# A change to a kernel

A Trainium2 kernel in raw Bass. Each change is traced through the code before it is run; then its result is given, and at the end why.

## The inputs

From the reference program:

~~~python
kernel_name = 'mk_conv_seq_d1_conv_nhwc512_ba675f'
_drawn_inputs = setup_inputs
def setup_inputs(seed: int = 0):
    np.random.seed(seed)
    _w = jnp.asarray
    def _rec_inputs():
        import jax
        import jax.numpy as jnp
        _gk = jax.random.key(seed)
        x = 7.22e-05 + 1 * jax.random.normal(jax.random.fold_in(_gk, 1), (16, 32, 32, 512), jnp.float32)
        return x
    x = _rec_inputs()
    def _L0_conv_setup():
        import jax, jax.numpy as jnp
        import numpy as np
        GROUPS = 32
        EPS = 1e-05
        HEAD_DIM = 64
        def group_norm(x, gamma, beta):
            B, L, C = x.shape
            g = x.reshape(B, L, GROUPS, C // GROUPS)
            mean = g.mean(axis=(1, 3), keepdims=True)
            var = g.var(axis=(1, 3), keepdims=True)
            g = (g - mean) * jax.lax.rsqrt(var + EPS)
            return g.reshape(B, L, C) * gamma + beta
        key = jax.random.key(seed)
        ks = jax.random.split(key, 4)
        B, H, W, C = (16, 32, 32, 512)
        x = jax.random.normal(ks[0], (B, H, W, C), dtype=jnp.float32)
        timesteps = jax.random.randint(ks[1], (B,), 0, 1000)
        gamma = jnp.ones((C,), jnp.float32)
        beta = jnp.zeros((C,), jnp.float32)
        w_qkv = jax.random.normal(ks[2], (C, 3 * C), dtype=jnp.float32) * (1.0 / np.sqrt(C))
        b_qkv = jnp.zeros((3 * C,), jnp.float32)
        w_out = jax.random.normal(ks[3], (C, C), dtype=jnp.float32) * (1.0 / np.sqrt(C))
        b_out = jnp.zeros((C,), jnp.float32)
        return {'x': x, 'timesteps': timesteps, 'gamma': gamma, 'beta': beta, 'w_qkv': w_qkv, 'b_qkv': b_qkv, 'w_out': w_out, 'b_out': b_out}
    _L0_conv_all = _L0_conv_setup()
    _L0_conv_in = {k: v for k, v in _L0_conv_all.items() if k in ('timesteps', 'gamma', 'beta', 'w_qkv', 'b_qkv', 'w_out', 'b_out', )}
    del _L0_conv_all
    return {
        "x": x,
        "L0_conv_timesteps": _L0_conv_in["timesteps"],
        "L0_conv_gamma": _L0_conv_in["gamma"],
        "L0_conv_beta": _L0_conv_in["beta"],
        "L0_conv_w_qkv": _L0_conv_in["w_qkv"],
        "L0_conv_b_qkv": _L0_conv_in["b_qkv"],
        "L0_conv_w_out": _L0_conv_in["w_out"],
        "L0_conv_b_out": _L0_conv_in["b_out"],
    }
def setup_inputs(seed=0):
    import zlib
    import numpy as np
    out = dict(_drawn_inputs(seed))
    spreads = {'L0_conv_gamma': (1.0, 0.2),
     'L0_conv_beta': (0.0, 0.1),
     'L0_conv_b_qkv': (0.0, 0.1),
     'L0_conv_b_out': (0.0, 0.1)}
    factors = {}
    for name, (base, spread) in spreads.items():
        noise = np.random.default_rng([zlib.crc32(name.encode()), seed]).standard_normal(out[name].shape)
        drawn = base * np.exp(spread * noise) if base else spread * noise
        out[name] = jnp.asarray(drawn.astype(out[name].dtype))
    for name, factor in factors.items():
        out[name] = (out[name] * factor).astype(out[name].dtype)
    return out
~~~

## The kernel

This version passes the check below. Parts that the changes do not touch are left out, as marked.

~~~python
from contextlib import ExitStack
import concourse.bass as bass
from concourse import mybir
F32 = mybir.dt.float32
F32R = mybir.dt.float32r
ALU = mybir.AluOpType
ACT = mybir.ActivationFunctionType
AX_X = mybir.AxisListType.X
P = 128
BATCH, HH, WW, C = 16, 32, 32, 512
L = HH * WW
D = 64
NH = C // D
NPAIR = NH // 2
CT = C // P
TT = L // P
HALF = 512
NHALF = L // HALF
GROUPS = 32
GC = C // GROUPS
EPS = 1e-5
SCALE = 1.0 / 8.0
STEPS = NH * TT
LAG = 2
NSLOT = 4
NRES = 4
QK_ITEMS = 2 * NHALF
def schedule(prepare_next):
    ahead = [[] for _ in range(STEPS + 1)]
    behind = [[] for _ in range(STEPS + 1)]
    def project(pair, steps):
        for i in range(QK_ITEMS):
            job = (pair, i // NHALF, i % NHALF)
            a, b = steps[2 * i:2 * i + 2]
            ahead[a] += [("qk_part", *job, 0), ("qk_part", *job, 1)]
            ahead[b] += [("qk_part", *job, 2), ("qk", *job)]
    def maxima(h, steps):
        for qt, s in enumerate(steps):
            ahead[s].insert(0, ("max", h, qt, 0))
            (behind if s < STEPS else ahead)[s].append(("max", h, qt, 1))
    for pair in range(1, NPAIR):
        end = 16 * pair - 10
        project(pair, [max(0, s) for s in (end - 8, end - 7, end - 5, end - 4, end - 3, end - 2, end - 1, end)])
    for h in range(1, NH):
        at = 8 * (h - 1) - 1
        maxima(h, [max(0, at), max(0, at + 1), at + 2, at + 3, at + 4, at + 5, at + 6, at + 6])
        ahead[at + 7].append(("max_row", h))
    for h in range(NH - 1):
        ahead[8 * h + 10].append(("denominator", h))
        ahead[8 * h + 11].append(("reciprocal_row", h))
    tail = ahead[STEPS]
    if prepare_next:
        for tt in range(TT):
            ahead[39 + tt].append(("x", tt))
        ahead[47].append(("group_mean",))
        ahead[48].append(("group_var",))
        project(0, range(50, 58))
        maxima(0, [58, 59, 60, 61, 62, 63, 63, 63])
        tail += [("v", 0), ("v", 1), ("max_row", 0), ("v", 2), ("denominator", NH - 1), ("v", 3)]
        tail += [("reciprocal_row", NH - 1)] + [("v", tt) for tt in range(4, TT)]
    else:
        tail += [("denominator", NH - 1), ("reciprocal_row", NH - 1)]
    tail += [("out", tt) for tt in range(TT)]
    return ahead, behind
def first_schedule():
    jobs = [("x", tt) for tt in range(TT)] + [("group_mean",), ("group_var",)]
    for i in range(QK_ITEMS):
        job = (0, i // NHALF, i % NHALF)
        jobs += [("qk_part", *job, ct) for ct in range(CT - 1)] + [("qk", *job)]
    jobs += [("max", 0, qt, half) for qt in range(TT) for half in range(NHALF)]
    return [jobs + [("max_row", 0)] + [("v", tt) for tt in range(TT)]], [[]]
class Jobs:
    def __init__(self, schedule, alternate):
        self.ahead, self.behind = schedule
        self.bank, self.no, self.total = {}, {}, [0, 0]
        for a, b in zip(self.ahead, self.behind):
            for job in (j for j in a + b if j[0] != "qk_part"):
                if alternate:
                    bank = len(self.no) % 2
                elif job[0] in ("v", "out"):
                    bank = job[1] % 2
                else:
                    bank = 0 if job[0] == "qk" else 1
                self.bank[job], self.no[job] = bank, self.total[bank]
                self.total[bank] += 1
FIRST = Jobs(first_schedule(), True)
LOOP = Jobs(schedule(True), False)
LAST = Jobs(schedule(False), False)
class Body:
    def __init__(self, b, prepares, jobs, loops):
        self.b = b
        self.prepares = prepares
        self.jobs, self.loops = jobs, loops
    def bank(self, job):
        return self.jobs.bank[("qk", *job[1:4]) if job[0] == "qk_part" else job]
    def before(self, bank):
        return 0 if self.loops is None else self.loops * LOOP.total[bank] + FIRST.total[bank]
    def free(self, job):
        return self.before(self.bank(job)) + self.jobs.no[job]
    def done(self, job):
        return self.before(self.bank(job)) + (self.jobs.no[job] + 1)
def build(nc, x, gamma, beta, w_qkv, b_qkv, w_out, b_out, out):
    x_flat = x.rearrange("b h w c -> (b h w c)")
    out_flat = out.rearrange("b h w c -> (b h w c)")
    with ExitStack() as ctx:
        def sb(name, shape, dt=F32):
            return ctx.enter_context(nc.sbuf_tensor(name, shape, dt))
        def ps(name, shape):
            return ctx.enter_context(nc.psum_tensor(name, shape, F32))
        def sem(name):
            return ctx.enter_context(nc.semaphore(name))
# ... lines 112 to 123 left out
        xn = sb("xn", [P, CT, L])
        bn = sb("bn", [P, CT, NHALF, 6])
        carrier = sb("carrier", [P, 1])
        chan = sb("chan", [P, CT, 2])
# ... lines 128 to 133 left out
        mul = sb("mul", [P, CT])
        off = sb("off", [P, CT])
# ... lines 136 to 143 left out
        neg_max = sb("neg_max", [TT, P], F32R)
# ... lines 145 to 149 left out
        recip_t = sb("recip_t", [TT, P])
        side = sb("side", [P, L])
        o_cat = sb("o_cat", [P, NPAIR, L])
        recip_dram = nc.dram_tensor("recip_dram", [TT, P], F32, kind="Internal").ap()
        def res(tt):
            return prob[:, (tt % NRES) // 2, (tt % 2) * HALF:(tt % 2 + 1) * HALF]
        scores = ps("scores", [P, 2, L])
        pv = ps("pv", [P, L])
        spare = ps("spare", [P, 2, HALF])
# ... lines 159 to 162 left out
        s_stat = sem("s_stat")
        s_rstd = sem("s_rstd")
        s_xn = sem("s_xn")
        s_filled = [sem(f"s_filled{i}") for i in range(2)]
        s_taken = [sem(f"s_taken{i}") for i in range(2)]
# ... lines 168 to 171 left out
        s_rowmax = sem("s_rowmax")
        s_shift = sem("s_shift")
        s_scores = sem("s_scores")
        s_exp = sem("s_exp")
        s_hi = sem("s_hi")
        s_lo = sem("s_lo")
        s_sum = sem("s_sum")
        s_pv = sem("s_pv")
        s_o_low = sem("s_o_low")
        s_o = sem("s_o")
        s_recip_row = sem("s_recip_row")
        s_recip_all = sem("s_recip_all")
        s_o_norm = sem("s_o_norm")
        s_res = [sem(f"s_res{i}") for i in range(NRES)]
        s_res_bias = sem("s_res_bias")
        s_store = [sem(f"s_store{i}") for i in range(NRES)]
        NLOAD = 16 * (2 * CT + 2 + 2 * 2 + 2)
        NCONST = 4
        NSTAT = 7
        NSUM = TT - 1
        first = Body(None, 0, FIRST, None)
        last = Body(BATCH - 1, None, LAST, BATCH - 1)
        def looped(b):
            return Body(b, b + 1, LOOP, b)
        def half(i):
            return slice(i * HALF, (i + 1) * HALF)
        def tile(i):
            return slice(i * P, (i + 1) * P)
        def tokens(dram, start):
            return dram[bass.ds(start, P * C)].rearrange("(p c) -> p c", c=C)
        def image_of(body, h):
            return body.prepares if h == 0 else body.b
        block = ctx.enter_context(nc.Block())
        @block.sync
        def _(sp):
            def early(value):
                return value if isinstance(value, int) else sp.snap(value)
            def start_of(n, tt):
                return early(n * (L * C) + tt * P * C)
# ... lines 211 to 225 left out
            def recip_rows(body, job):
                h = job[1]
                rows = slice(D * (h % 2), D * (h % 2) + D)
                sp.wait_ge(s_taken[body.bank(job)], body.done(job))
                sp.dma_start(recip_dram[:, :], recip_t[:, :]).then_inc(s_recip_row, 16)
                sp.wait_ge(s_recip_row, body.b * (16 * NH) + 16 * (h + 1))
                sp.dma_start(side[rows, :],
                             recip_dram.rearrange("(a t) p -> a (t p)", a=1).broadcast_to([D, L])
                             ).then_inc(s_recip_all, 16)
            def load_res(body, tt):
                b = body.b
                start = start_of(b, tt)
# ... lines 238 to 290 left out
        def _(pe):
            def project(job, bank, ct):
                pair, which, i = job[1:4]
                return pe.matmul(bank, wqkv[:, ct, which * C + pair * P:which * C + (pair + 1) * P],
                                 xn[:, ct, half(i)], start=(ct == 0), stop=(ct == CT - 1), skip_group_check=True)
            def do(body, job):
                kind = job[0]
                if kind == "qk_part":
                    whole = ("qk", *job[1:4])
                    bank = spare[:, body.bank(whole), :]
                    if job[4] == 0:
# ... lines 302 to 329 left out
                elif kind == "max":
                    _, h, qt, i = job
                    if h % 2 == 0 and qt == 0 and i == 0:
                        made = [("qk", h // 2, which, j) for which in range(2) for j in range(NHALF)]
                        other = [j for j in made if body.bank(j) != body.bank(job)]
                        if other:
                            pe.wait_ge(s_taken[body.bank(other[-1])], body.done(other[-1]))
                    mm = pe.matmul(bank, q_twin[:, h % NSLOT, tile(qt)], k_stack[:, h % NSLOT, half(i)],
                                   start=True, stop=True)
                elif kind == "max_row":
                    h = job[1]
                    pe.wait_ge(s_rowmax, image_of(body, h) * NH + (h + 1))
                    mm = pe.transpose(bank[0:TT, 0:P], mrow[:, :], ident[:, :])
                elif kind == "denominator":
                    h = job[1]
# ... lines 345 to 361 left out
            def step_scores(b, s):
                h, kt = s // TT, s % TT
                slot = h % NSLOT
                if kt == 0:
                    pe.wait_ge(s_shift, b * (16 * NH) + 16 * (h + 1))
                pe.wait_ge(s_exp, b * STEPS + max(s - 1, 0))
                for i in range(NHALF):
                    pe.matmul(scores[:, s % 2, half(i)], k_stack[:, slot, tile(kt)], q_twin[:, slot, half(i)],
                              start=True, stop=False)
                for i in range(NHALF):
                    mm = pe.matmul(scores[:, s % 2, half(i)], k_aug[:, slot, tile(kt)], q_aug[:, slot, half(i)],
                                   start=False, stop=True)
                mm.then_inc(s_scores, 1)
            def step_pv(b, s):
                h, kt = s // TT, s % TT
                if kt == 0:
                    pe.wait_ge(s_o, b * NH + h)
                v = v_stack[:, kt, h // 2, 2 * (h % 2):2 * (h % 2) + 2, :].rearrange("p a d -> p (a d)")
                pe.wait_ge(s_hi, b * STEPS + (s + 1))
                for i in range(NHALF):
                    pe.matmul(pv[:, half(i)], v, prob_hi[:, s % 2, half(i)], start=(kt == 0), stop=False)
                pe.wait_ge(s_lo, b * STEPS + (s + 1))
                for i in range(NHALF):
                    mm = pe.matmul(pv[:, half(i)], v, prob_lo[:, s % 2, half(i)], start=False,
                                   stop=(kt == TT - 1))
                mm.then_inc(s_pv, 1)
            def run(body):
                for bank in range(2):
                    pe.wait_ge(s_taken[bank], body.before(bank))
                for s, (ahead, behind) in enumerate(zip(body.jobs.ahead, body.jobs.behind)):
                    if s < STEPS:
                        step_scores(body.b, s)
                    for n, job in enumerate(ahead):
                        if s == STEPS and n < LAG:
                            step_pv(body.b, s - LAG + n)
                        do(body, job)
                    if LAG <= s < STEPS:
                        step_pv(body.b, s - LAG)
                    for job in behind:
                        do(body, job)
# ... lines 402 to 414 left out
        def _(act):
            def do(body, job):
                kind = job[0]
                bank = spare[:, body.bank(job), :]
                taken = s_taken[body.bank(job)]
                if kind in ("x", "qk", "v", "max_row", "reciprocal_row"):
                    act.wait_ge(s_filled[body.bank(job)], body.done(job))
                if kind == "x":
                    act.activation(xn[:, :, tile(job[1])], bank.rearrange("p (t c) -> p t c", t=CT), ACT.Copy
                                   ).then_inc(taken, 1)
                if kind == "qk":
                    _, pair, which, i = job
                    for e in range(2):
                        slot = (2 * pair + e) % NSLOT
                        rows = slice(D * e, D * e + D)
                        for to in ((q_twin[0:D, slot, half(i)], q_twin[D:P, slot, half(i)]),
                                   (k_stack[0:D, slot, half(i)], k_aug[0:D, slot, half(i)]))[which]:
                            hi = act.activation(to, bank[rows, :], ACT.Identity, bias=bqk[rows, which, pair:pair + 1])
                    hi.then_inc(s_qk_hi, 1)
                if kind == "v":
                    act.activation(v_stack[:, job[1], :, 0::3, :],
                                   bank.rearrange("p (a e d) -> p a e d", e=2, d=D), ACT.Copy).then_inc(s_v_hi, 1)
                if kind == "max_row":
                    h = job[1]
                    if body is not first:
                        act.wait_ge(s_shift, image_of(body, h) * (16 * NH) + 16 * h)
                    act.activation(neg_max[:, :], bank[0:TT, 0:P], ACT.Copy, scale=-1.0).then_inc(taken, 1)
                if kind == "reciprocal_row":
                    act.wait_ge(s_recip_row, body.b * (16 * NH) + 16 * job[1])
                    act.activation(recip_t[:, :], bank[0:TT, 0:P], ACT.Copy).then_inc(taken, 1)
            def step_exp(b, s):
                act.wait_ge(s_scores, b * STEPS + (s + 1))
                if s < 2:
                    for i in range(NRES):
                        act.wait_ge(s_store[i], b * 32)
                else:
                    h, kt = (s - 2) // TT, (s - 2) % TT
                    act.wait_ge(s_lo, b * STEPS + (s - 1))
                    act.wait_ge(s_sum, b * (NH * NSUM) + NSUM * h + max(kt, 1))
                act.activation(prob[:, s % 2, :], scores[:, s % 2, :], ACT.Exp, scale=SCALE).then_inc(s_exp, 1)
            def step_hi(b, s):
                act.wait_ge(s_exp, b * STEPS + (s + 1))
                act.wait_ge(s_pv, b * STEPS + max(s - 1, 0))
                act.activation(prob_hi[:, s % 2, :], prob[:, s % 2, :], ACT.Copy).then_inc(s_hi, 1)
            def take_o_low(b, h):
                act.wait_ge(s_pv, b * STEPS + TT * (h + 1))
                act.wait_ge(s_o_norm, b * NH + max(h - 1, 0))
                to, frm = D * (h % 2), D * (1 - h % 2)
                act.activation(side[to:to + D, :], pv[frm:frm + D, :], ACT.Copy).then_inc(s_o_low, 1)
            def run(body):
                for s, (ahead, behind) in enumerate(zip(body.jobs.ahead, body.jobs.behind)):
                    if s < STEPS:
                        step_exp(body.b, s)
                    else:
                        take_o_low(body.b, NH - 1)
                    for job in ahead:
                        do(body, job)
                    if s < STEPS:
                        if s > TT and (s - LAG + 1) % TT == 0:
                            take_o_low(body.b, (s - LAG + 1) // TT - 1)
                        step_hi(body.b, s)
                    for job in behind:
                        do(body, job)
            act.wait_ge(s_load, NLOAD)
            for job in FIRST.ahead[0]:
                do(first, job)
            with act.Fori(0, BATCH - 1) as b:
# ... lines 482 to 484 left out
        def _(dve):
            def do(body, job):
                kind, n = job[0], body.prepares
                bank = spare[:, body.bank(job), :]
                taken = s_taken[body.bank(job)]
                if kind in ("group_mean", "group_var", "max", "denominator", "out"):
                    dve.wait_ge(s_filled[body.bank(job)], body.done(job))
                if kind == "x" and job[1] == TT - 1:
                    for tt in (TT - 2, TT - 1):
                        dve.wait_ge(s_taken[body.bank(("x", tt))], body.done(("x", tt)))
                    for ct in range(CT):
                        for i in range(NHALF):
                            a = dve.bn_stats(bn[:, ct, i, :], xn[:, ct, half(i)])
                    a.then_inc(s_stat, 1)
                    dve.wait_ge(s_stat, n * NSTAT + 1)
                    dve.memset(carrier[:, :], 0.0)
                    for ct in range(CT):
                        a = dve.bn_aggr(chan[:, ct, :], bn[:, ct, :, :])
                    a.then_inc(s_stat, 1)
                if kind == "group_mean":
                    dve.tensor_copy(grp[:, :, :].rearrange("p t s -> p (t s)"), bank[:, 0:2 * CT]).then_inc(taken, 1)
                    dve.wait_ge(taken, body.done(job))
                    dve.tensor_tensor(dev[:, :], chan[:, :, 0], grp[:, :, 0], ALU.subtract).then_inc(s_stat, 1)
                    dve.wait_ge(s_stat, n * NSTAT + 3)
                    dve.tensor_tensor(dev2[:, :], dev[:, :], dev[:, :], ALU.mult).then_inc(s_stat, 1)
                if kind == "group_var":
# ... lines 511 to 515 left out
                    dve.tensor_tensor(moff[:, :], grp[:, :, 0], mul[:, :], ALU.mult).then_inc(s_stat, 1)
                    dve.wait_ge(s_stat, n * NSTAT + 6)
                    dve.tensor_tensor(off[:, :], beta_c[:, :], moff[:, :], ALU.subtract).then_inc(s_stat, 1)
                    dve.wait_ge(s_stat, n * NSTAT + 7)
                    for ct in range(CT):
                        dve.tensor_scalar(xn[:, ct, :], xn[:, ct, :], mul[:, ct:ct + 1], off[:, ct:ct + 1],
                                          ALU.mult, ALU.add).then_inc(s_xn, 1)
                if kind == "qk":
                    _, pair, which, i = job
                    before = image_of(body, pair) * (NPAIR * QK_ITEMS)
                    dve.wait_ge(s_qk_hi, before + (QK_ITEMS * pair + which * NHALF + i + 1))
                    for e in range(2):
                        slot = (2 * pair + e) % NSLOT
# ... lines 529 to 538 left out
                                      v_stack[:, tt, :, 0::3, :], ALU.subtract).then_inc(taken, 1)
                if kind == "max":
                    _, h, qt, i = job
                    dve.tensor_reduce(mx[:, qt, i:i + 1], bank, AX_X, ALU.max).then_inc(taken, 1)
                    if qt == TT - 1 and i == NHALF - 1:
                        for j in range(NHALF):
                            end = ("max", h, qt, j)
                            dve.wait_ge(s_taken[body.bank(end)], body.done(end))
                        dve.tensor_tensor(mrow[:, :], mx[:, :, 0], mx[:, :, 1], ALU.max).then_inc(s_rowmax, 1)
                if kind == "denominator":
                    dve.reciprocal(recip[:, :], bank[:, 0:TT]).then_inc(taken, 1)
# ... lines 550 to 552 left out
                    dve.tensor_tensor(res(tt), bank, res(tt), ALU.add).then_inc(taken, 1)
            def step_lo(b, s):
                dve.wait_ge(s_hi, b * STEPS + (s + 1))
                dve.wait_ge(s_pv, b * STEPS + max(s - 1, 0))
                dve.tensor_tensor(prob_lo[:, s % 2, :], prob[:, s % 2, :], prob_hi[:, s % 2, :], ALU.subtract
                                  ).then_inc(s_lo, 1)
            def add_o(b, h):
                rows = slice(D * (h % 2), D * (h % 2) + D)
                dve.wait_ge(s_o_low, b * NH + (h + 1))
                dve.tensor_tensor(o_cat[rows, h // 2, :], pv[rows, :], side[rows, :], ALU.add).then_inc(s_o, 1)
            def run(body):
                for s, (ahead, behind) in enumerate(zip(body.jobs.ahead, body.jobs.behind)):
                    if s == STEPS:
                        add_o(body.b, NH - 1)
                    for job in ahead + behind:
                        do(body, job)
                    if s < STEPS:
                        if s > TT and (s - LAG + 1) % TT == 0:
                            add_o(body.b, (s - LAG + 1) // TT - 1)
                        step_lo(body.b, s)
            dve.memset(ones[:, :], 1.0).then_inc(s_const, 1)
            dve.memset(k_aug[D:D + 1, :, :].bitcast(F32), 1.0).then_inc(s_const, 1)
            dve.memset(side[:, half(1)], 1.0).then_inc(s_bias, 1)
            dve.wait_ge(s_load, NLOAD)
            dve.wait_ge(s_bias, 1)
# ... lines 578 to 588 left out
        def _(pool):
            def do(body, s, job):
                kind, b = job[0], body.b
                if kind == "group_var":
                    pool.wait_ge(s_taken[body.bank(job)], body.done(job))
                    pool.tensor_tensor(rstd[:, :], gvar[:, :], power[:, :], ALU.pow).then_inc(s_rstd, 1)
                if kind == "reciprocal_row":
                    h = job[1]
                    rows = slice(D * (h % 2), D * (h % 2) + D)
                    pool.wait_ge(s_sum, b * (NH * NSUM) + NSUM * (s // TT) + s % TT)
                    pool.wait_ge(s_o, b * NH + (h + 1))
                    pool.wait_ge(s_recip_all, b * (16 * NH) + 16 * (h + 1))
                    pool.tensor_tensor(o_cat[rows, h // 2, :], o_cat[rows, h // 2, :], side[rows, :], ALU.mult
                                       ).then_inc(s_o_norm, 1)
                    pool.wait_ge(s_o_norm, b * NH + (h + 1))
                if kind == "out":
                    tt = job[1]
                    pool.wait_ge(s_res[tt % NRES], b * 32 + 16 * (tt // NRES + 1))
                    pool.tensor_tensor(res(tt), res(tt), bias_all[:, :], ALU.add).then_inc(s_res_bias, 1)
            def step_sum(b, s):
                h, kt = s // TT, s % TT
                total = key_sum[:, h % 2, :]
                pool.wait_ge(s_exp, b * STEPS + (s + 1))
                if kt == 1:
                    if h >= 2:
                        pool.wait_ge(s_recip_row, b * (16 * NH) + 16 * (h - 1))
                    pool.tensor_tensor(total, prob[:, 0, :], prob[:, 1, :], ALU.add).then_inc(s_sum, 1)
                else:
                    pool.wait_ge(s_sum, b * (NH * NSUM) + NSUM * h + (kt - 1))
                    pool.tensor_tensor(total, total, prob[:, s % 2, :], ALU.add).then_inc(s_sum, 1)
            def run(body):
                for s, (ahead, behind) in enumerate(zip(body.jobs.ahead, body.jobs.behind)):
                    if s < STEPS and s % TT:
                        step_sum(body.b, s)
                    for job in ahead + behind:
                        do(body, s, job)
            pool.memset(ident[:, :], 0.0).then_inc(s_build, 1)
            pool.memset(group[:, :], 1.0 / GC).then_inc(s_build, 1)
            pool.memset(power[:, :], -0.5).then_inc(s_build, 1)
            pool.wait_ge(s_build, 3)
            pool.affine_select(out=ident[:, :], in_=ident[:, :], compare_op=ALU.not_equal, fill=1.0, base=0,
                               pattern=[[-1, P]], channel_multiplier=1).then_inc(s_const, 1)
            blocks = group[:, :].rearrange("p (g c) -> p g c", c=GC)
            pool.affine_select(out=blocks, in_=blocks, compare_op=ALU.is_ge, fill=0.0, base=0,
                               pattern=[[-GC, P // GC], [0, GC]], channel_multiplier=1).then_inc(s_build, 1)
            pool.wait_ge(s_build, 4)
            pool.affine_select(out=blocks, in_=blocks, compare_op=ALU.is_ge, fill=0.0, base=GC - 1,
                               pattern=[[GC, P // GC], [0, GC]], channel_multiplier=-1).then_inc(s_const, 1)
            pool.wait_ge(s_bias, 6)
            for job in FIRST.ahead[0]:
                do(first, 0, job)
            with pool.Fori(0, BATCH - 1) as b:
                run(looped(b))
            run(last)
_INS = {"x": "x", "L0_conv_gamma": "gamma", "L0_conv_beta": "beta", "L0_conv_w_qkv": "w_qkv",
        "L0_conv_b_qkv": "b_qkv", "L0_conv_w_out": "w_out", "L0_conv_b_out": "b_out"}
def kernel(**inputs):
# ... lines 646 to 650 left out
    for name, arg in _INS.items():
        a = np.ascontiguousarray(inputs[name])
        arrays[f"in_{arg}"] = a
        args[arg] = nc.dram_tensor(f"in_{arg}", a.shape, mybir.dt.from_np(a.dtype), kind="ExternalInput").ap()
    out = nc.dram_tensor("out_0", (BATCH, HH, WW, C), F32, kind="ExternalOutput").ap()
# ... lines 656 to 659 left out
~~~

## The check

Each version is built for the chip and then run in the instruction-level simulator with its race detector on. The run must end, and the outputs must be finite and agree with the reference within bounds. A version can fail by a data race, a semaphore race, a deadlock, NaN or inf, wrong values, a read of memory that it has not written, or a refusal by the build. The simulator fills memory that was never written with NaN and refuses most reads of bytes that still belong to an earlier tile.

## Change 1, to the kernel above

~~~diff
--- before.py
+++ after.py
@@ -25,67 +25,106 @@
 NSLOT = 4
 NRES = 4
 QK_ITEMS = 2 * NHALF
+PV_COST, PART_COST = 0.9, 0.86
+COST = {"x": 0.5, "group_mean": 0.1, "group_var": 0.1, "qk": 0.86, "v": 3.5, "max": 0.2, "max_row": 0.2,
+        "denominator": 1.8, "reciprocal_row": 0.2, "out": 3.5}
+READ = {"x": 0.8, "group_mean": 0.3, "group_var": 0.3, "qk": 3.5, "v": 1.5, "max": 0.8, "max_row": 0.4,
+        "denominator": 0.4, "reciprocal_row": 0.4, "out": 0.8}
+NO_BANK = ("qk_part", "statistics", "normalize")
+def of_next(job):
+    kind, n = job[0], job[1]
+    return kind in ("qk", "qk_part") and (n == 0 or job[1:4] in EARLY) or kind in ("max", "max_row") and n < 2
+EARLY = [(1, 0, 0)]
+def whole_qk(job):
+    return [("qk_part", *job, ct) for ct in range(CT - 1)] + [("qk", *job)]
 def schedule(prepare_next):
     ahead = [[] for _ in range(STEPS + 1)]
     behind = [[] for _ in range(STEPS + 1)]
-    def project(pair, steps):
-        for i in range(QK_ITEMS):
-            job = (pair, i // NHALF, i % NHALF)
-            a, b = steps[2 * i:2 * i + 2]
-            ahead[a] += [("qk_part", *job, 0), ("qk_part", *job, 1)]
-            ahead[b] += [("qk_part", *job, 2), ("qk", *job)]
+    def project(jobs, start):
+        for i, job in enumerate(jobs):
+            entries = whole_qk(job)
+            behind[start + 2 * i] += entries[:2]
+            behind[start + 2 * i + 1] += entries[2:]
     def maxima(h, steps):
         for qt, s in enumerate(steps):
-            ahead[s].insert(0, ("max", h, qt, 0))
-            (behind if s < STEPS else ahead)[s].append(("max", h, qt, 1))
+            ahead[s].append(("max", h, qt, 0))
+            behind[s].append(("max", h, qt, 1))
+    def qk_jobs(pair):
+        return [(pair, i // NHALF, i % NHALF) for i in range(QK_ITEMS)]
     for pair in range(1, NPAIR):
-        end = 16 * pair - 10
-        project(pair, [max(0, s) for s in (end - 8, end - 7, end - 5, end - 4, end - 3, end - 2, end - 1, end)])
-    for h in range(1, NH):
-        at = 8 * (h - 1) - 1
-        maxima(h, [max(0, at), max(0, at + 1), at + 2, at + 3, at + 4, at + 5, at + 6, at + 6])
-        ahead[at + 7].append(("max_row", h))
+        jobs = [job for job in qk_jobs(pair) if job not in EARLY]
+        project(jobs, 0 if pair == 1 else 16 * pair - 18)
+    if prepare_next:
+        for tt in range(TT):
+            behind[38 + tt].append(("x", tt))
+        for i in range(CT):
+            behind[38 + TT // 2 + i].append(("statistics", i, 0))
+        for i in range(CT):
+            behind[38 + TT + i // 2].append(("statistics", i, 1))
+        behind[48].append(("group_mean",))
+        behind[49].append(("group_var",))
+        for i in range(CT):
+            behind[50 + i // 2].append(("normalize", i))
+        project(qk_jobs(0), 51)
+        maxima(0, range(59, 64))
+    for h in range(2, NH):
+        at = 8 * (h - 1) - 2
+        maxima(h, range(at, at + 8))
+        behind[at + 8].append(("max_row", h))
     for h in range(NH - 1):
-        ahead[8 * h + 10].append(("denominator", h))
-        ahead[8 * h + 11].append(("reciprocal_row", h))
+        behind[8 * h + 9].append(("denominator", h))
+        behind[8 * h + 10].append(("reciprocal_row", h))
     tail = ahead[STEPS]
     if prepare_next:
+        max0 = [("max", 0, qt, i) for qt in range(5, TT) for i in range(NHALF)]
+        max1 = [("max", 1, qt, i) for qt in range(TT) for i in range(NHALF)]
+        tail += [("v", 0), *max0[:2], ("v", 1), ("denominator", NH - 1), *max0[2:4], ("v", 2)]
+        tail += [("reciprocal_row", NH - 1), *max0[4:], *whole_qk(EARLY[0]), ("max_row", 0)]
         for tt in range(TT):
-            ahead[39 + tt].append(("x", tt))
-        ahead[47].append(("group_mean",))
-        ahead[48].append(("group_var",))
-        project(0, range(50, 58))
-        maxima(0, [58, 59, 60, 61, 62, 63, 63, 63])
-        tail += [("v", 0), ("v", 1), ("max_row", 0), ("v", 2), ("denominator", NH - 1), ("v", 3)]
-        tail += [("reciprocal_row", NH - 1)] + [("v", tt) for tt in range(4, TT)]
+            tail += [("out", tt), *max1[2 * tt:2 * tt + 2]]
+        tail += [("v", 3), ("max_row", 1)] + [("v", tt) for tt in range(4, TT)]
     else:
-        tail += [("denominator", NH - 1), ("reciprocal_row", NH - 1)]
-    tail += [("out", tt) for tt in range(TT)]
+        tail += [("denominator", NH - 1), ("reciprocal_row", NH - 1)] + [("out", tt) for tt in range(TT)]
     return ahead, behind
 def first_schedule():
-    jobs = [("x", tt) for tt in range(TT)] + [("group_mean",), ("group_var",)]
+    jobs = [("x", tt) for tt in range(TT)] + [("statistics", ct, i) for i in range(NHALF) for ct in range(CT)]
+    jobs += [("group_mean",), ("group_var",)] + [("normalize", ct) for ct in range(CT)]
     for i in range(QK_ITEMS):
-        job = (0, i // NHALF, i % NHALF)
-        jobs += [("qk_part", *job, ct) for ct in range(CT - 1)] + [("qk", *job)]
-    jobs += [("max", 0, qt, half) for qt in range(TT) for half in range(NHALF)]
-    return [jobs + [("max_row", 0)] + [("v", tt) for tt in range(TT)]], [[]]
+        jobs += whole_qk((0, i // NHALF, i % NHALF))
+    jobs += [("max", 0, qt, half) for qt in range(TT) for half in range(NHALF)] + [("max_row", 0)]
+    for job in EARLY:
+        jobs += whole_qk(job)
+    jobs += [("max", 1, qt, half) for qt in range(TT) for half in range(NHALF)] + [("max_row", 1)]
+    return [jobs + [("v", tt) for tt in range(TT)]], [[]]
 class Jobs:
-    def __init__(self, schedule, alternate):
+    def __init__(self, schedule):
         self.ahead, self.behind = schedule
         self.bank, self.no, self.total = {}, {}, [0, 0]
+        now, free, held = 0.0, [0.0, 0.0], None
         for a, b in zip(self.ahead, self.behind):
-            for job in (j for j in a + b if j[0] != "qk_part"):
-                if alternate:
-                    bank = len(self.no) % 2
-                elif job[0] in ("v", "out"):
-                    bank = job[1] % 2
-                else:
-                    bank = 0 if job[0] == "qk" else 1
-                self.bank[job], self.no[job] = bank, self.total[bank]
-                self.total[bank] += 1
-FIRST = Jobs(first_schedule(), True)
-LOOP = Jobs(schedule(True), False)
-LAST = Jobs(schedule(False), False)
+            now += PV_COST
+            for n, job in enumerate(a + b):
+                if n == len(a):
+                    now += PV_COST
+                part = job[0] == "qk_part"
+                whole = ("qk", *job[1:4]) if part else job
+                if job[0] in NO_BANK and not part:
+                    continue
+                if whole not in self.bank:
+                    bank = 0 if free[0] <= free[1] else 1
+                    if held is not None:
+                        bank = 1 - held
+                    self.bank[whole], self.no[whole] = bank, self.total[bank]
+                    self.total[bank] += 1
+                bank = self.bank[whole]
+                now = max(now, free[bank]) + (PART_COST if part else COST[job[0]])
+                if job[0] in ("qk", "qk_part"):
+                    held = bank if part else None
+                if not part:
+                    free[bank] = now + READ[job[0]]
+FIRST = Jobs(first_schedule())
+LOOP = Jobs(schedule(True))
+LAST = Jobs(schedule(False))
 class Body:
     def __init__(self, b, prepares, jobs, loops):
         self.b = b
@@ -199,8 +238,13 @@
             return slice(i * P, (i + 1) * P)
         def tokens(dram, start):
             return dram[bass.ds(start, P * C)].rearrange("(p c) -> p c", c=C)
-        def image_of(body, h):
-            return body.prepares if h == 0 else body.b
+        def image_of(body, job):
+            return body.prepares if of_next(job) else body.b
+        def last_of_banks(body, jobs):
+            return [[job for job in jobs if body.bank(job) == i][-1] for i in range(2)
+                    if any(body.bank(job) == i for job in jobs)]
+        def divided_at(s):
+            return s // TT - 2 if s % TT == 0 and s >= 2 * TT else None
         block = ctx.enter_context(nc.Block())
         @block.sync
         def _(sp):
@@ -295,6 +339,8 @@
                                  xn[:, ct, half(i)], start=(ct == 0), stop=(ct == CT - 1), skip_group_check=True)
             def do(body, job):
                 kind = job[0]
+                if kind in ("statistics", "normalize"):
+                    return
                 if kind == "qk_part":
                     whole = ("qk", *job[1:4])
                     bank = spare[:, body.bank(whole), :]
@@ -330,7 +376,8 @@
                 elif kind == "max":
                     _, h, qt, i = job
                     if h % 2 == 0 and qt == 0 and i == 0:
-                        made = [("qk", h // 2, which, j) for which in range(2) for j in range(NHALF)]
+                        made = [("qk", h // 2, which, j) for which in range(2) for j in range(NHALF)
+                                if (h // 2, which, j) not in EARLY]
                         other = [j for j in made if body.bank(j) != body.bank(job)]
                         if other:
                             pe.wait_ge(s_taken[body.bank(other[-1])], body.done(other[-1]))
@@ -338,7 +385,7 @@
                                    start=True, stop=True)
                 elif kind == "max_row":
                     h = job[1]
-                    pe.wait_ge(s_rowmax, image_of(body, h) * NH + (h + 1))
+                    pe.wait_ge(s_rowmax, image_of(body, job) * NH + (h + 1))
                     mm = pe.transpose(bank[0:TT, 0:P], mrow[:, :], ident[:, :])
                 elif kind == "denominator":
                     h = job[1]
@@ -364,7 +411,8 @@
                 slot = h % NSLOT
                 if kt == 0:
                     pe.wait_ge(s_shift, b * (16 * NH) + 16 * (h + 1))
-                pe.wait_ge(s_exp, b * STEPS + max(s - 1, 0))
+                if s >= 2:
+                    pe.wait_ge(s_exp, b * STEPS + (s - 1))
                 for i in range(NHALF):
                     pe.matmul(scores[:, s % 2, half(i)], k_stack[:, slot, tile(kt)], q_twin[:, slot, half(i)],
                               start=True, stop=False)
@@ -374,7 +422,7 @@
                 mm.then_inc(s_scores, 1)
             def step_pv(b, s):
                 h, kt = s // TT, s % TT
-                if kt == 0:
+                if kt == 0 and h > 0:
                     pe.wait_ge(s_o, b * NH + h)
                 v = v_stack[:, kt, h // 2, 2 * (h % 2):2 * (h % 2) + 2, :].rearrange("p a d -> p (a d)")
                 pe.wait_ge(s_hi, b * STEPS + (s + 1))
@@ -391,6 +439,8 @@
                 for s, (ahead, behind) in enumerate(zip(body.jobs.ahead, body.jobs.behind)):
                     if s < STEPS:
                         step_scores(body.b, s)
+                    if s == STEPS:
+                        pe.wait_ge(s_exp, body.b * STEPS + STEPS)
                     for n, job in enumerate(ahead):
                         if s == STEPS and n < LAG:
                             step_pv(body.b, s - LAG + n)
@@ -415,6 +465,8 @@
         def _(act):
             def do(body, job):
                 kind = job[0]
+                if kind in NO_BANK:
+                    return
                 bank = spare[:, body.bank(job), :]
                 taken = s_taken[body.bank(job)]
                 if kind in ("x", "qk", "v", "max_row", "reciprocal_row"):
@@ -437,44 +489,44 @@
                 if kind == "max_row":
                     h = job[1]
                     if body is not first:
-                        act.wait_ge(s_shift, image_of(body, h) * (16 * NH) + 16 * h)
+                        act.wait_ge(s_shift, image_of(body, job) * (16 * NH) + 16 * h)
                     act.activation(neg_max[:, :], bank[0:TT, 0:P], ACT.Copy, scale=-1.0).then_inc(taken, 1)
                 if kind == "reciprocal_row":
-                    act.wait_ge(s_recip_row, body.b * (16 * NH) + 16 * job[1])
+                    if job[1] > 0:
+                        act.wait_ge(s_recip_row, body.b * (16 * NH) + 16 * job[1])
                     act.activation(recip_t[:, :], bank[0:TT, 0:P], ACT.Copy).then_inc(taken, 1)
             def step_exp(b, s):
                 act.wait_ge(s_scores, b * STEPS + (s + 1))
-                if s < 2:
-                    for i in range(NRES):
-                        act.wait_ge(s_store[i], b * 32)
-                else:
+                if s >= 2:
                     h, kt = (s - 2) // TT, (s - 2) % TT
                     act.wait_ge(s_lo, b * STEPS + (s - 1))
                     act.wait_ge(s_sum, b * (NH * NSUM) + NSUM * h + max(kt, 1))
                 act.activation(prob[:, s % 2, :], scores[:, s % 2, :], ACT.Exp, scale=SCALE).then_inc(s_exp, 1)
             def step_hi(b, s):
                 act.wait_ge(s_exp, b * STEPS + (s + 1))
-                act.wait_ge(s_pv, b * STEPS + max(s - 1, 0))
+                if s >= 2:
+                    act.wait_ge(s_pv, b * STEPS + (s - 1))
                 act.activation(prob_hi[:, s % 2, :], prob[:, s % 2, :], ACT.Copy).then_inc(s_hi, 1)
             def take_o_low(b, h):
                 act.wait_ge(s_pv, b * STEPS + TT * (h + 1))
-                act.wait_ge(s_o_norm, b * NH + max(h - 1, 0))
+                if h >= 2:
+                    act.wait_ge(s_o_norm, b * NH + (h - 1))
                 to, frm = D * (h % 2), D * (1 - h % 2)
                 act.activation(side[to:to + D, :], pv[frm:frm + D, :], ACT.Copy).then_inc(s_o_low, 1)
             def run(body):
                 for s, (ahead, behind) in enumerate(zip(body.jobs.ahead, body.jobs.behind)):
                     if s < STEPS:
                         step_exp(body.b, s)
-                    else:
-                        take_o_low(body.b, NH - 1)
-                    for job in ahead:
-                        do(body, job)
-                    if s < STEPS:
                         if s > TT and (s - LAG + 1) % TT == 0:
                             take_o_low(body.b, (s - LAG + 1) // TT - 1)
                         step_hi(body.b, s)
-                    for job in behind:
+                    else:
+                        take_o_low(body.b, NH - 1)
+                    for job in ahead + behind:
                         do(body, job)
+                if body is not last:
+                    for i in range(NRES):
+                        act.wait_ge(s_store[i], body.b * 32 + 32)
             act.wait_ge(s_load, NLOAD)
             for job in FIRST.ahead[0]:
                 do(first, job)
@@ -485,22 +537,25 @@
         def _(dve):
             def do(body, job):
                 kind, n = job[0], body.prepares
-                bank = spare[:, body.bank(job), :]
-                taken = s_taken[body.bank(job)]
+                if kind not in NO_BANK:
+                    bank = spare[:, body.bank(job), :]
+                    taken = s_taken[body.bank(job)]
                 if kind in ("group_mean", "group_var", "max", "denominator", "out"):
                     dve.wait_ge(s_filled[body.bank(job)], body.done(job))
-                if kind == "x" and job[1] == TT - 1:
-                    for tt in (TT - 2, TT - 1):
-                        dve.wait_ge(s_taken[body.bank(("x", tt))], body.done(("x", tt)))
-                    for ct in range(CT):
-                        for i in range(NHALF):
-                            a = dve.bn_stats(bn[:, ct, i, :], xn[:, ct, half(i)])
-                    a.then_inc(s_stat, 1)
-                    dve.wait_ge(s_stat, n * NSTAT + 1)
-                    dve.memset(carrier[:, :], 0.0)
-                    for ct in range(CT):
-                        a = dve.bn_aggr(chan[:, ct, :], bn[:, ct, :, :])
-                    a.then_inc(s_stat, 1)
+                if kind == "statistics":
+                    _, ct, i = job
+                    if ct == 0:
+                        tiles = [("x", tt) for tt in range(i * TT // 2, (i + 1) * TT // 2)]
+                        for x_job in last_of_banks(body, tiles):
+                            dve.wait_ge(s_taken[body.bank(x_job)], body.done(x_job))
+                    a = dve.bn_stats(bn[:, ct, i, :], xn[:, ct, half(i)])
+                    if ct == CT - 1 and i == NHALF - 1:
+                        a.then_inc(s_stat, 1)
+                        dve.wait_ge(s_stat, n * NSTAT + 1)
+                        dve.memset(carrier[:, :], 0.0)
+                        for j in range(CT):
+                            a = dve.bn_aggr(chan[:, j, :], bn[:, j, :, :])
+                        a.then_inc(s_stat, 1)
                 if kind == "group_mean":
                     dve.tensor_copy(grp[:, :, :].rearrange("p t s -> p (t s)"), bank[:, 0:2 * CT]).then_inc(taken, 1)
                     dve.wait_ge(taken, body.done(job))
@@ -516,13 +571,15 @@
                     dve.tensor_tensor(moff[:, :], grp[:, :, 0], mul[:, :], ALU.mult).then_inc(s_stat, 1)
                     dve.wait_ge(s_stat, n * NSTAT + 6)
                     dve.tensor_tensor(off[:, :], beta_c[:, :], moff[:, :], ALU.subtract).then_inc(s_stat, 1)
-                    dve.wait_ge(s_stat, n * NSTAT + 7)
-                    for ct in range(CT):
-                        dve.tensor_scalar(xn[:, ct, :], xn[:, ct, :], mul[:, ct:ct + 1], off[:, ct:ct + 1],
-                                          ALU.mult, ALU.add).then_inc(s_xn, 1)
+                if kind == "normalize":
+                    ct = job[1]
+                    if ct == 0:
+                        dve.wait_ge(s_stat, n * NSTAT + 7)
+                    dve.tensor_scalar(xn[:, ct, :], xn[:, ct, :], mul[:, ct:ct + 1], off[:, ct:ct + 1],
+                                      ALU.mult, ALU.add).then_inc(s_xn, 1)
                 if kind == "qk":
                     _, pair, which, i = job
-                    before = image_of(body, pair) * (NPAIR * QK_ITEMS)
+                    before = image_of(body, job) * (NPAIR * QK_ITEMS)
                     dve.wait_ge(s_qk_hi, before + (QK_ITEMS * pair + which * NHALF + i + 1))
                     for e in range(2):
                         slot = (2 * pair + e) % NSLOT
@@ -541,8 +598,8 @@
                     _, h, qt, i = job
                     dve.tensor_reduce(mx[:, qt, i:i + 1], bank, AX_X, ALU.max).then_inc(taken, 1)
                     if qt == TT - 1 and i == NHALF - 1:
-                        for j in range(NHALF):
-                            end = ("max", h, qt, j)
+                        for end in last_of_banks(body, [("max", h, j // NHALF, j % NHALF)
+                                                        for j in range(TT * NHALF)]):
                             dve.wait_ge(s_taken[body.bank(end)], body.done(end))
                         dve.tensor_tensor(mrow[:, :], mx[:, :, 0], mx[:, :, 1], ALU.max).then_inc(s_rowmax, 1)
                 if kind == "denominator":
@@ -553,7 +610,8 @@
                     dve.tensor_tensor(res(tt), bank, res(tt), ALU.add).then_inc(taken, 1)
             def step_lo(b, s):
                 dve.wait_ge(s_hi, b * STEPS + (s + 1))
-                dve.wait_ge(s_pv, b * STEPS + max(s - 1, 0))
+                if s >= 2:
+                    dve.wait_ge(s_pv, b * STEPS + (s - 1))
                 dve.tensor_tensor(prob_lo[:, s % 2, :], prob[:, s % 2, :], prob_hi[:, s % 2, :], ALU.subtract
                                   ).then_inc(s_lo, 1)
             def add_o(b, h):
@@ -564,12 +622,14 @@
                 for s, (ahead, behind) in enumerate(zip(body.jobs.ahead, body.jobs.behind)):
                     if s == STEPS:
                         add_o(body.b, NH - 1)
-                    for job in ahead + behind:
+                    for job in ahead:
                         do(body, job)
                     if s < STEPS:
                         if s > TT and (s - LAG + 1) % TT == 0:
                             add_o(body.b, (s - LAG + 1) // TT - 1)
                         step_lo(body.b, s)
+                    for job in behind:
+                        do(body, job)
             dve.memset(ones[:, :], 1.0).then_inc(s_const, 1)
             dve.memset(k_aug[D:D + 1, :, :].bitcast(F32), 1.0).then_inc(s_const, 1)
             dve.memset(side[:, half(1)], 1.0).then_inc(s_bias, 1)
@@ -592,19 +652,20 @@
                 if kind == "group_var":
                     pool.wait_ge(s_taken[body.bank(job)], body.done(job))
                     pool.tensor_tensor(rstd[:, :], gvar[:, :], power[:, :], ALU.pow).then_inc(s_rstd, 1)
-                if kind == "reciprocal_row":
-                    h = job[1]
-                    rows = slice(D * (h % 2), D * (h % 2) + D)
-                    pool.wait_ge(s_sum, b * (NH * NSUM) + NSUM * (s // TT) + s % TT)
-                    pool.wait_ge(s_o, b * NH + (h + 1))
-                    pool.wait_ge(s_recip_all, b * (16 * NH) + 16 * (h + 1))
-                    pool.tensor_tensor(o_cat[rows, h // 2, :], o_cat[rows, h // 2, :], side[rows, :], ALU.mult
-                                       ).then_inc(s_o_norm, 1)
-                    pool.wait_ge(s_o_norm, b * NH + (h + 1))
+                if kind == "reciprocal_row" and job[1] == NH - 1:
+                    divide(b, s, NH - 1)
                 if kind == "out":
                     tt = job[1]
                     pool.wait_ge(s_res[tt % NRES], b * 32 + 16 * (tt // NRES + 1))
                     pool.tensor_tensor(res(tt), res(tt), bias_all[:, :], ALU.add).then_inc(s_res_bias, 1)
+            def divide(b, s, h):
+                rows = slice(D * (h % 2), D * (h % 2) + D)
+                pool.wait_ge(s_sum, b * (NH * NSUM) + NSUM * (s // TT) + s % TT)
+                pool.wait_ge(s_o, b * NH + (h + 1))
+                pool.wait_ge(s_recip_all, b * (16 * NH) + 16 * (h + 1))
+                pool.tensor_tensor(o_cat[rows, h // 2, :], o_cat[rows, h // 2, :], side[rows, :], ALU.mult
+                                   ).then_inc(s_o_norm, 1)
+                pool.wait_ge(s_o_norm, b * NH + (h + 1))
             def step_sum(b, s):
                 h, kt = s // TT, s % TT
                 total = key_sum[:, h % 2, :]
@@ -620,6 +681,8 @@
                 for s, (ahead, behind) in enumerate(zip(body.jobs.ahead, body.jobs.behind)):
                     if s < STEPS and s % TT:
                         step_sum(body.b, s)
+                    if divided_at(s) is not None:
+                        divide(body.b, s, divided_at(s))
                     for job in ahead + behind:
                         do(body, s, job)
             pool.memset(ident[:, :], 0.0).then_inc(s_build, 1)
~~~

### Trace

1. Hunks in order.
- Constants, `of_next`, `EARLY=[(1,0,0)]`: cost tables only pick between the two `spare` banks.
- `schedule`: projections and maxima move; `x`, `statistics` and `normalize` move; the tail gains head 1's maxima and one pair-1 projection. `first_schedule` gains `EARLY`, `("max",1,...)` and `("max_row",1)`.
- `Jobs`: simulated bank choice with `held`.
- `image_of`, `last_of_banks`, `divided_at`: helpers.
- PE: skips non-bank kinds; `s_exp`, `s_o` and `s_rowmax` waits altered.
- ACT: `s_shift`, `s_recip_row`, `s_store`, `s_pv` and `s_o_norm` waits altered; `take_o_low` precedes jobs.
- DVE: statistics and normalize split up; the order of jobs against `step_lo` changes.
- Pool: `divide` moves to `divided_at(s)` for heads 0 to 6.

2. Bank bookkeeping. Could a held accumulation be interrupted in its own bank? After `qk_part`, `held = bank`, and the next whole job takes `bank = 1 - held`. `qk` itself is already in `self.bank`, and it resets `held` to None. Bank numbers grow in issue order, so `no`, `free` and `done` stay consistent. At a body's start `pe.wait_ge(s_taken[bank], body.before(bank))` covers both banks. This closes.

3. Slots of `q_twin` and `k_stack`. Pair 2 starts at 14, so its first whole `qk` is in behind[15], after `step_scores(15)`, the last read of slots 0 and 1 by heads 0 and 1. Pair 3 has its first whole in behind[31], after `step_scores(31)`. Pair 0 of the next image has its first in behind[52]; head 5 ended at 47. `EARLY` writes slots 2 and 3 in the tail, after score step 63. Matmuls complete in program order by the Trainium skill's TensorE page, so `s_filled` of the projection implies those reads are over. This closes.

4. `s_qk_hi` numbering. Pair 0 gives 1..4 of an image, `EARLY` gives 4·1+0+0+1 = 5, then (1,0,1) gives 6. Among the `qk` jobs, `image_of` returns `prepares` for pair 0 and `(1,0,0)`, and `body.b` for the rest. In the loop `EARLY` follows pair 0 in the tail. This agrees.

5. Statistics. `("statistics",0,0)` is in behind[42], after x 0..3 (38..41), and `last_of_banks` waits the last of them on each bank. Half 1 begins at 46 after x 7 at 45. `s_stat` still gets one increment for bn_stats and one for bn_aggr. xn is overwritten from 38, and pair 3's projections end at 37 in PE order, before x 0 is filled. This closes.

6. `mrow` for head 1 after head 0. DVE writes `mrow` only after `s_filled` of the last head-1 maximum, which PE issues after the head-0 transpose. PE order closes it.

7. `neg_max` for head 1 after head 0. Who reads it? ACT writes `neg_max[:, :]` in `max_row`; PE's `s_shift` wait values step by 16 per head, so the row is carried to `q_aug` by a DMA that increments `s_shift` (shift_row is left out). The reuse guard is
`if body is not first: act.wait_ge(s_shift, image_of(body, job) * (16 * NH) + 16 * h)`.
- Middle trip: loop body b, head 2: b·128+32, so heads 0 and 1 are carried. Tail: `max_row` 0 waits (b+1)·128, `max_row` 1 waits (b+1)·128+16. Fine.
- FIRST: before, it held only `max_row` 0, where a wait would be for 0. Now it holds `max_row` 0 and `max_row` 1. For the second the guard would be 16, but `body is not first` is false, so ACT issues no `s_shift` wait.

8. Could another chain order it? ACT's write needs `s_filled` of `max_row` 1. PE's transpose needs `s_rowmax >= 2` from DVE. DVE's reduce needs `s_filled` of the head-1 maxima; those need `q_twin`/`k_stack` and bank releases by ACT and DVE. Among printed lines PE first waits on `s_shift` in `step_scores`, after FIRST. ACT's `taken` increment for `max_row` 0 says only that `neg_max` was written, not that the DMA has read it. Printed DVE and Pool lines wait on no `s_shift`. A wait inside SP would not hold ACT. So the DMA read of head 0's `neg_max` and ACT's overwrite for head 1 are unordered. Four matmuls and 16 maxima lie between them, so the values are probably right; the ordering is still absent.

9. Removed waits at an image's start. Exp at s<2 lost its `s_store` wait, but `act.wait_ge(s_store[i], body.b * 32 + 32)` at the body's end replaces it: two stores of 16 per semaphore. `step_hi` at s<2: ACT has already waited all of `s_pv` in `take_o_low(NH-1)`. DVE's `step_lo` follows `add_o(NH-1)`, which waited on ACT. The scores banks are covered by the new `s_exp` wait for all STEPS at the tail. These close.

10. `side` reuse. `denominator` h is in behind[8h+9], and `add_o(h)` runs in the same step before behind on DVE. The recip DMA into `side` comes after `reciprocal_row`, so after that read. `take_o_low(h)` with h>=2 waits `s_o_norm` b·8+h-1, hence divides 0..h-2. For h=2 at s=25, divide 0 ran at s=16: no cycle.

11. `recip_dram` reuse. Writing head h+1 needs the side DMA of head h to have read it. Middle case: `reciprocal_row` h+1 is at 8h+18, and exp(8h+18) waited the sum of step 8h+17, which Pool issues after divide h at 8h+16, whose wait includes `s_recip_all`. Closed. Last: divide 6 is at s=64, after every sum, and `take_o_low(7)` waits only b·8+6, divides 0..5. `recip_rows` for head 7 waits `s_taken` and not `s_recip_all`. No printed wait orders its DRAM write after head 6's broadcast read; the Trainium skill's DMA page states that the same queue does not order two DMAs. SP's `run` is left out, so this is a second, later suspicion.

12. Deadlock look: Pool's divide at s=16 needs `s_recip_all` of head 0, from behind[10]. Its tail divide of 6 needs behind[58]. Both are issued earlier, with no dependence on later Pool work. No cycle appears.

13. Weighing. No value fault and no deadlock emerged. The first fault met is in the preamble: the second ACT write of `neg_max` in FIRST, with its `s_shift` guard skipped by `body is not first`, against head 0's shift DMA still reading. It is unordered on every schedule unless unseen lines add an edge. The `recip_dram` overlap for head 7 ranks second. The race detector is expected to report a data race.

Verdict before the run: it fails with a data race (chance of passing: 9 in 100).

### Result

The version failed with a data race.

~~~text
RaceCondition: Single-core race (core 0)
WRITE(neg_max) without proper synchronization with prior op READ(neg_max) that updates s_shift to 16, but this WRITE only waited on s_shift >= 0. The prior op is SDMA packets on HWDGE queue of SP (qSPDynamicHW) engines 0,1,2,3,4,5,6,7 (#24 on engine 0).
Prior Instruction I-83 :  SP DMACopy wait:S[s_taken0]>=15 out=[dt.float32@q_aug_set+262144:[[4096, 1], [128, 8], [1, 128]]] in=[dt.float32@neg_max_set:[[128, 8], [1, 1], [1, 128]]] queue=qSPDynamicHW mode=Copy oob_is_err=True cce_op=AluOpType.bypass single_packet=False ant_dge_precooked=False  update:S[s_shift]+=16
Current Instruction I-3775 : ACT Activation wait:S[s_filled1]>=24 out=[dt.float32r@neg_max_set:[[128, 8], [1, 128]]] in=[dt.float32@spare_set+512:[[1024, 8], [1, 128]], 0, -1, 0] func=ActivationFunctionType.Copy  update:S[s_taken1]++1
~~~

## Trying a fix

Step 7 found this fault: I-3775 is `max_row` 1 of `FIRST`, I-83 is head 0's shift DMA, and the missing guard is `s_shift` at 16. Step 11's `recip_dram` overwrite for head 7 has the same gap, so it gets an `s_recip_all` wait.

~~~diff
--- before.py
+++ after.py
@@ -272,4 +272,5 @@
                 rows = slice(D * (h % 2), D * (h % 2) + D)
                 sp.wait_ge(s_taken[body.bank(job)], body.done(job))
+                sp.wait_ge(s_recip_all, body.b * (16 * NH) + 16 * h)
                 sp.dma_start(recip_dram[:, :], recip_t[:, :]).then_inc(s_recip_row, 16)
                 sp.wait_ge(s_recip_row, body.b * (16 * NH) + 16 * (h + 1))
@@ -489,5 +490,5 @@
                 if kind == "max_row":
                     h = job[1]
-                    if body is not first:
+                    if body is not first or h > 0:
                         act.wait_ge(s_shift, image_of(body, job) * (16 * NH) + 16 * h)
                     act.activation(neg_max[:, :], bank[0:TT, 0:P], ACT.Copy, scale=-1.0).then_inc(taken, 1)
~~~

For `first`, `image_of` gives 0, so head 1 waits for 16 and head 0 still skips. The SP wait counts only side loads that SP issued earlier, so neither wait makes a cycle; it also keeps head 7's increments out of Pool's wait for head 6. No memory is added. The main risk is another race in the moved tail or in a left-out line that the early stop in the preamble hid. Chance of passing: 72 in 100.

The patched version failed with a data race.

~~~text
RaceCondition: Single-core race (core 0)
WRITE(mx) without proper synchronization with prior op READ(mx) which is DVE instruction #123, but this WRITE is only synchronized with DVE instructions through #122.
Prior Instruction I-5706 : DVE TensorTensor wait:S[s_taken1]>=R[DVE_tmp_5700] out=[dt.float32@mrow_set:[[8, 128], [1, 8]]] in=[dt.float32@mx_set:[[16, 128], [2, 8]], dt.float32@mx_set+1:[[16, 128], [2, 8]]] op=AluOpType.max  update:S[s_rowmax]++1
Current Instruction I-5710 : DVE TensorReduce wait:S[s_filled0]>=R[DVE_tmp_5707] out=[dt.float32@mx_set:[[16, 128], [1, 1]]] in=[dt.float32@spare_set:[[1024, 128], [1, 512]]] op=AluOpType.max axis=AxisListType.X  update:S[s_taken0]++1
~~~

### A second try, on top of the first

The first fault is gone, and one behind it shows. I-5706 reads `mx` for `mrow` and increments `s_rowmax`; I-5710 then writes `mx`, having waited only on `s_filled0`. For h >= 2 the last maximum of head h is in behind[8h-3]. Change 1 puts `max_row` h in behind[8h-2], but head h+1's first maximum in ahead[8h-2]. PE therefore fills that maximum before its `s_rowmax` wait, and the fill proves nothing about the read. Before the change `max_row` came one step earlier than the next head's maxima. In `FIRST` and the tail it still precedes them. A DVE wait on `s_rowmax` for all earlier heads, at each head's first reduction, supplies the order and leaves the new schedule alone.

~~~diff
--- before.py
+++ after.py
@@ -598,4 +598,6 @@
                 if kind == "max":
                     _, h, qt, i = job
+                    if qt == 0 and i == 0:
+                        dve.wait_ge(s_rowmax, image_of(body, job) * NH + h)
                     dve.tensor_reduce(mx[:, qt, i:i + 1], bank, AX_X, ALU.max).then_inc(taken, 1)
                     if qt == TT - 1 and i == NHALF - 1:
~~~

The wait counts one increment per earlier head: 0 and 1 in `FIRST`, then `image_of` times 8 plus h. All of them come from earlier DVE instructions, so it cannot deadlock, and later increments follow it. Heads 0 and 1 take the next image's number, in step with the tail. `mrow` is still protected by the PE transpose. The remaining risk is a race or a wrong count in later steps, above all around left-out lines that load `res`. Chance of passing: 75 in 100.

The patched version passed the check.

The run confirms that the two races the messages showed are gone and that no other check fails; the patched version was not run on a chip. It cures both faults. The SP wait on `s_recip_all` was tested by no run alone, and SP's `run` is left out, so the need for it is not proven. For heads 1 to 6 it repeats the order that step 11 traced; for head 7 it keeps SP from writing `recip_dram` while head 6's side load is in flight. The `s_rowmax` wait repeats existing order for heads 0, 1 and 2. Whether a chip would meet the second race is not shown: both accesses to `mx` are DVE's own, in its in-order queue.

## Why change 1 failed

By the Trainium skill's DMA page, only the full completion count says that a DMA has finished, so ACT may overwrite its source only after it. The old `FIRST` had one `max_row`, with no earlier DMA to wait for.

The second fault's rule: a wait on PE's fill orders DVE's write after DVE's own earlier read only if PE, before the fill, had already waited for that read or for something ordered after it.

On a chip the first edge is missing too. Between the two writes lie four projection matmuls and 16 maxima, so a late DMA read is improbable but not excluded (not run).

The trace in hindsight. The verdict before the first run was right, and steps 7 and 8 decided it. Step 7 inferred the reading DMA, since shift_row is left out; the first message confirms it. Step 11's second suspicion, head 7's `recip_dram` write against head 6's broadcast read, is settled by neither message; the patched version orders the two with a wait. Omitted: step 6 checked `mrow` but not `mx`, so the trace missed the race that stopped the second run. It concerns heads 2 to 6, whose `("max_row", h)` now follows `("max", h + 1, 0, 0)` in PE's order.

To carry over. When a prologue that ran a job once now runs it twice, recheck each guard that skips a wait for the whole prologue: unless another chain already orders the reuse, only the first use of the buffer may skip it, and where the reader is a DMA, a compute engine may overwrite the buffer only once the DMA is known complete, as its full completion count shows. When jobs move past each other, recheck also the buffers that relied on another engine's wait for their order.
